# A change to a kernel

A Trainium2 kernel in Tile. Each change is traced through the code before it is run; then its result is given, and at the end why.

## The inputs

From the reference program:

~~~python
kernel_name = 'mk_seq_preln_d2_jaxref_r4_1a75cc'
~~~

The reference program's inputs, by name, type and shape:

~~~text
L0_attn_x: float32 [2, 1024, 1024]
L0_attn_wq: float32 [1024, 1024]
L0_attn_wk: float32 [1024, 256]
L0_attn_wv: float32 [1024, 256]
L0_attn_wo: float32 [1024, 1024]
L0_ffn_W_res: float32 [16, 1024]
L0_ffn_W_pre: float32 [4, 1024]
L0_ffn_W_post: float32 [4, 1024]
L0_ffn_H_res_base: float32 [4, 4]
L0_ffn_H_pre_base: float32 [4]
L0_ffn_H_post_base: float32 [4]
L0_ffn_gate: float32 [1]
L0_ffn_W_branch: float32 [256, 256]
L1_attn_Wq: float32 [1024, 1024]
L1_attn_Wk: float32 [1024, 256]
L1_attn_Wv: float32 [1024, 256]
L1_attn_Wo: float32 [1024, 1024]
L1_ffn_W_base: float32 [1024, 1024]
L1_ffn_b_base: float32 [1024]
L1_ffn_W_gate: float32 [8, 1024]
L1_ffn_W_thr: float32 [1024]
L1_ffn_b_thr: float32 [1]
L1_ffn_A_w: float32 [8, 16, 1024]
L1_ffn_B_w: float32 [8, 1024, 16]
~~~

## The kernel

This version passes the check below. Lines that stand in the diff are not repeated here, as marked.

~~~python
from contextlib import ExitStack
import concourse.bass as bass
import concourse.tile as tile
from concourse import mybir
# ... lines 5 to 10 stand in the diff
PSUM = bass.MemoryType.PSUM
DRAM = bass.MemoryType.DRAM
B, S, D = 2, 1024, 1024
P = 128
NC = D // P
NT = S // P
TB = 256
NB = S // TB
TPB = TB // P
HD = 32
SCALE = 1.0 / 32.0**0.5
NS, C = 4, 256
ITERS = 50
INV_TAU = 10.0
RMS_EPS = 1.1920929e-07
LN_EPS = 1e-5
# ... lines 27 to 50 stand in the diff
    ps_s = pool("ps_s", 2, space=PSUM)
    ps_t = pool("ps_t", 2, space=PSUM)
    ps_a = pool("ps_a", 2, space=PSUM)
# ... lines 54 to 63 stand in the diff
    nc.gpsimd.memset(ln_eps, LN_EPS)
# ... lines 65 to 78 stand in the diff
        nc.scalar.activation(dst, lg, AF.Exp, scale=-0.5)
    def ln_stats(mr, x):
        st = small.tile([P, 2, nc.vector.BN_STATS_DIM], FP, name="st")
        for h in range(2):
            nc.vector.bn_stats(st[:, h, :], x[:, h * 512 : (h + 1) * 512])
        mv = small.tile([P, 2], FP, name="mv")
        nc.vector.bn_aggr(mv, st.rearrange("p h s -> p (h s)"))
# ... lines 86 to 266 stand in the diff
            )
        nc.vector.tensor_copy(lg[:, t, :], ps[:, :24])
    def mix_weights(mrs, lg):
        ms = sinkp.tile([P, NT], FP, name="ms")
        nc.vector.tensor_tensor(ms, mrs[:, :, 1], mrs[:, :, 1], ALU.mult)
        nc.vector.tensor_tensor(ms, ms, mrs[:, :, 2], ALU.mult)
        rms = sinkp.tile([P, NT], FP, name="rms")
        rsqrt(rms, ms, rms_eps)
        nc.vector.tensor_tensor(lg, lg, rms.unsqueeze(2).to_broadcast([P, NT, 24]), ALU.mult)
        nc.vector.tensor_tensor(lg, lg, base.unsqueeze(1).to_broadcast([P, NT, 24]), ALU.add)
        pph = sinkp.tile([P, NT * 2, 4], FP, name="pph")
        red = sinkp.tile([P, NT * 2], FP, name="red")
        red_b = red.unsqueeze(2).to_broadcast([P, NT * 2, 4])
        nc.vector.tensor_copy(pph.rearrange("p (t k) n -> p t (k n)", k=2), lg[:, :, 16:24])
        nc.vector.tensor_reduce(red, pph, AX.X, ALU.max)
        nc.vector.tensor_tensor(pph, pph, red_b, ALU.subtract)
        nc.scalar.activation(pph, pph, AF.Exp)
        nc.vector.tensor_reduce(red, pph, AX.X, ALU.add)
        nc.vector.reciprocal(red, red)
        nc.vector.tensor_tensor(pph, pph, red_b, ALU.mult)
        lz = sinkp.tile([P, NT, NS, NS], FP, name="lz")
        ex = sinkp.tile([P, NT, NS, NS], FP, name="ex")
        sm = sinkp.tile([P, NT, NS], FP, name="sm")
# ... lines 290 to 303 stand in the diff
                nc.scalar.activation(ex, lz, AF.Exp)
                nc.vector.tensor_reduce(sm, ev, AX.X, ALU.add)
                nc.scalar.activation(sm, sm, AF.Ln)
                nc.vector.tensor_tensor(lv, lv, sb, ALU.subtract)
        hres = sinkp.tile([P, NT, NS * NS], FP, name="hres")
        nc.scalar.activation(hres, lz.rearrange("p t i j -> p t (i j)"), AF.Exp)
        nc.vector.tensor_scalar(hres, hres, g_res, None, ALU.mult)
        hd = hres[:, :, 0 : NS * NS : NS + 1]
# ... lines 312 to 318 stand in the diff
            nc.vector.scalar_tensor_tensor(
                xpre, z[:, n * C : (n + 1) * C], pph[:, t, 0, n : n + 1], xpre,
# ... lines 321 to 327 stand in the diff
                ps[:, :C], xpT[:, c, :], wbr[:, c, :], start=(c == 0), stop=(c == 1)
            )
        y = mixp.tile([P, C], FP, name="y")
# ... lines 331 to 407 stand in the diff
            gs = small.tile([P, 2], FP, name="gs")
            nc.scalar.activation(ge, gl[:, :NE], AF.Exp, bias=gm, accum_out=gs[:, 0:1])
            nc.scalar.activation(gs[:, 1:2], gl[:, NE : NE + 1], AF.Exp, bias=nbthr, scale=-1.0)
            nc.vector.tensor_scalar(gs[:, 1:2], gs[:, 1:2], 1.0, None, ALU.add)
            gr = small.tile([P, 2], FP, name="gr")
# ... lines 413 to 421 stand in the diff
            wz = small.tile([P, 1], FP, name="wz")
            nc.vector.tensor_scalar(wz, ws, 0.0, None, ALU.is_equal)
            nc.vector.tensor_tensor(ws, ws, wz, ALU.add)
            nc.vector.reciprocal(ws, ws)
# ... lines 426 to 457 stand in the diff
    from concourse.bass_utils import run_bass_kernel_spmd
    g = {k: np.asarray(v) for k, v in inputs.items()}
# ... lines 460 to 479 stand in the diff
    arrays["bthr"] = g["L1_ffn_b_thr"].reshape(1, 1)
    arrays = {f"in_{k}": np.ascontiguousarray(v) for k, v in arrays.items()}
    nc = bacc.Bacc("TRN2", target_bir_lowering=False, num_devices=1)
    args = {
        k[3:]: nc.dram_tensor(k, v.shape, mybir.dt.from_np(v.dtype), kind="ExternalInput").ap()
        for k, v in arrays.items()
    }
    out = nc.dram_tensor("out_dram", (B * S, D), FP, kind="ExternalOutput").ap()
    with tile.TileContext(nc) as tc:
        kernel_body(tc, args, out)
    r = run_bass_kernel_spmd(nc, [arrays], core_ids=[0])
    return r.results[0]["out_dram"].reshape(B, S, D)
~~~

## The check

Each version is built for the chip and then run in the instruction-level simulator with its race detector on. The run must end, and the outputs must be finite and agree with the reference within bounds. A version can fail by a data race, a semaphore race, a deadlock, NaN or inf, wrong values, a read of memory that it has not written, or a refusal by the build. The simulator fills memory that was never written with NaN and refuses most reads of bytes that still belong to an earlier tile. Tile gives a tile its slot at its first write; tiles of one tag take their slots in the order in which the code first writes them, while other ready work may be reordered; a deadlock over slots is found when the kernel is built. The race detector takes semaphore waits and drains, with what follows from them, as order. Queue order serves between TensorE's matmuls and transposes, except in the row-tile case below; on another engine it does not order a compute instruction's write after an earlier compute instruction's read, whatever the distance. It also counts as data races, when nothing orders them, two engines on one PSUM bank and 32-partition quadrant, reads included; two matmuls from different row tiles of one tiling mode into one bank and quadrant; and two Pool instructions in which different Q7 cores both read or both write the same 16 partitions, the cores being counted from each operand's start partition. A wait on an engine's compute instruction covers its earlier compute instructions. Most reads of SBUF or PSUM bytes last written under another tensor's name are refused, padding included.

## Change 1, to the kernel above

~~~diff
--- before.py
+++ after.py
@@ -5,6 +5,8 @@
 from concourse._compat import with_exitstack
 from concourse.masks import make_identity
 FP = mybir.dt.float32
+FPR = mybir.dt.float32r
+BF = mybir.dt.bfloat16
 AF = mybir.ActivationFunctionType
 ALU = mybir.AluOpType
 AX = mybir.AxisListType
@@ -27,24 +29,24 @@
 NE, R = 8, 16
 MAX_THR = 0.125
 LORA_SCALE = 2.0
-MASKED = 1e30
+MASKED = -1e30
+FW = (384, 384, 394)
 @with_exitstack
 def kernel_body(ctx: ExitStack, tc: tile.TileContext, a: dict, out: bass.AP):
     nc = tc.nc
     def pool(name, bufs, **kw):
         return ctx.enter_context(tc.tile_pool(name=name, bufs=bufs, **kw))
     const = pool("const", 1)
-    wp = pool("w", 1)
-    tabp = pool("tab", 2)
-    kvp = pool("kv", 1)
-    xp = pool("x", 5)
-    actp = pool("act", 1)
-    ropep = pool("rope", 2)
+    wp = pool("w", 24)
+    rp = pool("r", 6)
+    ep = pool("e", 10)
+    op = pool("o", 4)
+    vp = pool("v", 2)
+    xp = pool("x", 4)
     zp = pool("z", 2)
-    pp = pool("p", 5)
-    ptp = pool("pt", 3)
-    otp = pool("ot", 1)
-    mixp = pool("mix", 2)
+    tabp = pool("tab", 1)
+    vst = pool("vst", 2)
+    mixp = pool("mix", 1)
     sinkp = pool("sink", 2)
     small = pool("small", 4)
     dram = pool("dram", 1, space=DRAM)
@@ -54,10 +56,12 @@
     nc.scalar.preload_act_table_set("natural_log_exp_and_others")
     ident = const.tile([P, P], FP)
     make_identity(nc, ident)
-    cmask = const.tile([P, P], FP)
+    ident_r = const.tile([P, P], FPR)
+    nc.vector.tensor_copy(ident_r, ident)
+    cmask = const.tile([P, S], BF)
     nc.gpsimd.memset(cmask, 0.0)
     nc.gpsimd.affine_select(
-        out=cmask, in_=cmask, compare_op=ALU.is_ge, fill=MASKED, base=0,
+        out=cmask[:, S - P :], in_=cmask[:, S - P :], compare_op=ALU.is_ge, fill=MASKED, base=0,
         pattern=[[-1, P]], channel_multiplier=1,
     )
     ln_eps = const.tile([P, 1], FP)
@@ -65,14 +69,10 @@
     rms_eps = const.tile([P, 1], FP)
     nc.gpsimd.memset(rms_eps, RMS_EPS)
     x1_d = [dram.tile([S, D], FP, name=f"x1_{b}") for b in range(B)]
+    x2_d = [dram.tile([S, D], FP, name=f"x2_{b}") for b in range(B)]
     x3_d = [dram.tile([S, D], FP, name=f"x3_{b}") for b in range(B)]
-    copies = [0]
-    def evacuate(dst, src):
-        copies[0] += 1
-        if copies[0] % 2:
-            nc.vector.tensor_copy(dst, src)
-        else:
-            nc.scalar.copy(dst, src)
+    def dma(dst, src):
+        nc.sync.dma_start(dst.bitcast(FP), src.bitcast(FP))
     def rsqrt(dst, src, eps):
         lg = small.tile(list(dst.shape), FP, name="rsq")
         nc.scalar.activation(lg, src, AF.Ln, bias=eps)
@@ -86,181 +86,236 @@
         rsqrt(mr[:, 1:2], mv[:, 1:2], ln_eps)
         nc.vector.tensor_copy(mr[:, 0:1], mv[:, 0:1])
         nc.vector.tensor_copy(mr[:, 2:3], mv[:, 1:2])
-    def normed(x, mr):
+    def normed(eng, x, mr):
         z = zp.tile([P, D], FP, name="z")
-        nc.vector.tensor_scalar(z, x, mr[:, 0:1], mr[:, 1:2], ALU.subtract, ALU.mult)
+        eng.tensor_scalar(z, x, mr[:, 0:1], mr[:, 1:2], ALU.subtract, ALU.mult)
         return z
-    def transposed(dst, src, n):
-        for g in range(0, n, 4):
-            m = min(4, n - g)
-            tp = ps_t.tile([P, 4, P], FP, name="tp")
-            for i in range(m):
-                nc.tensor.transpose(tp[:, i, :], src[:, (g + i) * P : (g + i + 1) * P], ident)
-            evacuate(dst[:, g : g + m, :], tp[:, :m, :])
-    def load_attention(n):
-        w = {}
-        w["wq"] = wp.tile([P, NC, D], FP, name=f"wq{n}", tag="wbig0")
-        w["wk"] = wp.tile([P, NC, 256], FP, name=f"wk{n}", tag="wsmall0")
-        w["wv"] = wp.tile([P, NC, 256], FP, name=f"wv{n}", tag="wsmall1")
-        w["wo"] = wp.tile([P, NC, D], FP, name=f"wo{n}", tag="wbig1")
-        w["perm"] = const.tile([P, P], FP, name=f"perm{n}")
-        w["n"] = n
-        nc.gpsimd.dma_start(w["perm"], a[f"perm{n}"])
-        for k in ("wq", "wk", "wv", "wo"):
-            src = a[f"{k}{n}"].rearrange("(c p) m -> p c m", p=P)
-            for c in range(0, NC, 2):
-                nc.gpsimd.dma_start(w[k][:, c : c + 2, :], src[:, c : c + 2, :])
-        return w
-    def attention_block(w, kv, blk, xs):
-        kT, v = kv
-        n = w["n"]
-        xT = actp.tile([P, NC, TB], FP, name="xT")
+    def transposed(src, g):
+        tp = ps_t.tile([P, 4, P], FP, name="tp", tag="t")
+        for i in range(4):
+            nc.tensor.transpose(tp[:, i, :], src[:, (4 * g + i) * P : (4 * g + i + 1) * P], ident)
+        return tp
+    def split(hi, lo, src, eng):
+        nc.scalar.copy(hi, src)
+        eng.tensor_tensor(lo, src, hi.bitcast(FP), ALU.subtract)
+    def three(mm, wh, wl, xh, xl, first, last):
+        mm(wh, xh, first, False)
+        mm(wh, xl, False, False)
+        mm(wl, xh, False, last)
+    def load_split(name, rows, c0, c1, hi, lo, k):
+        raw = xp.tile([P, D], FP, name="raw", tag="x")
+        nc.sync.dma_start(raw[:, : c1 - c0], a[name][rows, c0:c1])
+        nc.vector.tensor_copy(hi, raw[:, : c1 - c0])
+        (nc.gpsimd if k % 3 == 2 else nc.vector).tensor_tensor(
+            lo, raw[:, : c1 - c0], hi.bitcast(FP), ALU.subtract
+        )
+    def wtile(name):
+        return wp.tile([P, D], FPR, name=name, tag="w")
+    def chunk(c):
+        return slice(c * P, (c + 1) * P)
+    def load_projections(n):
+        kv, q = [], []
+        for c in range(NC):
+            w = wtile("wkv").rearrange("p (k m) -> p k m", k=2)
+            load_split(f"wkv{n}", chunk(c), 0, 512, w[:, 0, :], w[:, 1, :], c)
+            kv.append((w[:, 0, :], w[:, 1, :]))
+        for c in range(NC):
+            w = wtile("wqh"), wtile("wql")
+            load_split(f"wq{n}", chunk(c), 0, D, w[0], w[1], c)
+            q.append(w)
+        return q, kv
+    def load_square(name):
+        ws = []
+        for c in range(NC):
+            w = wtile("woh"), wtile("wol")
+            load_split(name, chunk(c), 0, D, w[0], w[1], c)
+            ws.append(w)
+        return ws
+    def project_block(n, weights, b, blk, xs, qd, kd, vd):
+        wq, wkv = weights
+        tok = slice(blk * TB, (blk + 1) * TB)
+        zh = [rp.tile([P, 4, TB], FPR, name=f"zh{g}", tag="r") for g in range(2)]
+        zl = [rp.tile([P, 4, TB], FPR, name=f"zl{g}", tag="r") for g in range(2)]
         for i, xt in enumerate(xs):
             mr = small.tile([P, 3], FP, name="mr")
             ln_stats(mr, xt)
-            transposed(xT[:, :, i * P : (i + 1) * P], normed(xt, mr), NC)
+            z = normed(nc.gpsimd, xt, mr)
+            for g in range(2):
+                cols = slice(i * P, (i + 1) * P)
+                split(zh[g][:, :, cols], zl[g][:, :, cols], transposed(z, g), nc.vector)
         cos = tabp.tile([P, TB], FP, name="cos")
-        sin = tabp.tile([P, TB], FP, name="sin")
-        nc.sync.dma_start(cos, a[f"cos{n}"][:, blk * TB : (blk + 1) * TB])
-        nc.sync.dma_start(sin, a[f"sin{n}"][:, blk * TB : (blk + 1) * TB])
+        sin = tabp.tile([P, 2, TB], FP, name="sin")
+        nc.sync.dma_start(cos, a["cos"][:, tok])
+        nc.sync.dma_start(sin, a["sin"].rearrange("p (h t) -> p h t", h=2)[:, :, tok])
         cos_b = cos.unsqueeze(1).to_broadcast([P, 2, TB])
-        sin_b = sin.unsqueeze(1).to_broadcast([P, 2, TB])
-        qT = actp.tile([P, NC, TB], FP, name="qT")
-        def project(wt, c0, dst, scale):
-            ps = ps_s.tile([P, 2, 2, TB], FP, name="ps_qk", tag="s")
-            for i in range(2):
+        def rotated(ws, c0):
+            ps = ps_s.tile([P, 2, TB], FP, name="ps_qk", tag="s")
+            for h in range(2):
+                cols = slice(c0 + h * P, c0 + (h + 1) * P)
                 for c in range(NC):
-                    nc.tensor.matmul(
-                        ps[:, 0, i, :],
-                        wt[:, c, (c0 + i) * P : (c0 + i + 1) * P],
-                        xT[:, c, :],
-                        start=(c == 0),
-                        stop=(c == NC - 1),
-                    )
-            raw = ropep.tile([P, 2, TB], FP, name="raw")
-            nc.scalar.activation(raw, ps[:, 0], AF.Copy, scale=scale)
-            nc.tensor.matmul(
-                ps[:, 1].rearrange("p i t -> p (i t)"), w["perm"],
-                raw.rearrange("p i t -> p (i t)"), start=True, stop=True,
-            )
-            tmp = ropep.tile([P, 2, TB], FP, name="tmp")
-            nc.vector.tensor_tensor(tmp, ps[:, 1], sin_b, ALU.mult)
-            nc.gpsimd.tensor_tensor(raw, raw, cos_b, ALU.mult)
-            nc.gpsimd.tensor_tensor(dst, raw, tmp, ALU.add)
-        project(w["wk"], 0, kT[:, :, blk * TB : (blk + 1) * TB], 1.0)
+                    three(
+                        lambda w, x, s0, s1: nc.tensor.matmul(ps[:, h, :], w, x, start=s0, stop=s1),
+                        ws[c][0][:, cols], ws[c][1][:, cols],
+                        zh[c // 4][:, c % 4, :], zl[c // 4][:, c % 4, :], c == 0, c == NC - 1,
+                    )
+            y = ep.tile([P, 2, TB], FP, name="y", tag="e")
+            w = ep.tile([P, 2, TB], FP, name="yw", tag="e")
+            nc.vector.tensor_tensor(y, ps, cos_b, ALU.mult)
+            for h in range(2):
+                nc.vector.tensor_tensor(w[:, h, :], ps[:, 1 - h, :], sin[:, h, :], ALU.mult)
+            nc.gpsimd.tensor_tensor(y, y, w, ALU.add)
+            hi = ep.tile([P, 2, TB], FPR, name="yh", tag="e")
+            lo = ep.tile([P, 2, TB], FPR, name="yl", tag="e")
+            split(hi, lo, y, nc.vector)
+            return hi, lo
+        for part, y in enumerate(rotated(wkv, 0)):
+            dma(kd[part, :, :, :, tok].rearrange("f i h t -> (i h) f t"), y)
         for i in range(TPB):
             ps = ps_a.tile([P, 512], FP, name="ps_v", tag="a")
+            cols = slice(i * P, (i + 1) * P)
             for c in range(NC):
-                nc.tensor.matmul(
-                    ps[:, :256], xT[:, c, i * P : (i + 1) * P], w["wv"][:, c, :],
-                    start=(c == 0), stop=(c == NC - 1),
+                three(
+                    lambda x, w, s0, s1: nc.tensor.matmul(ps[:, :256], x, w, start=s0, stop=s1),
+                    zh[c // 4][:, c % 4, cols], zl[c // 4][:, c % 4, cols],
+                    wkv[c][0][:, 256:512], wkv[c][1][:, 256:512], c == 0, c == NC - 1,
                 )
-            evacuate(v[:, blk * TPB + i, :], ps[:, :256])
-        for c0 in range(0, NC, 2):
-            project(w["wq"], c0, qT[:, c0 : c0 + 2, :], -SCALE)
-        for i, xt in enumerate(xs):
+            v = vst.tile([P, 256], FP, name="v")
+            nc.scalar.copy(v, ps[:, :256])
             t = blk * TPB + i
+            nc.sync.dma_start(vd[t * P : (t + 1) * P, :], v)
+        for hp in range(4):
+            for part, y in enumerate(rotated(wq, hp * 256)):
+                for i in range(TPB):
+                    dma(
+                        qd[blk * TPB + i][hp, part].rearrange("f i h t -> (i h) f t"),
+                        y[:, :, i * P : (i + 1) * P],
+                    )
+    def attend(n, wo, b, qd, kd, vd, x_src, finish):
+        ks = []
+        for g in range(8):
+            k = wtile("ks")
+            for p0, part in ((0, 0), (32, 0), (64, 1)):
+                dma(k[p0 : p0 + 32, :], kd[part, :, :, g, :].rearrange("f i t -> (f i) t"))
+            nc.gpsimd.memset(k[96:98, :].bitcast(FP), 1.0)
+            ks.append(k)
+        v = []
+        for half in range(2):
+            vt = vp.tile([P, 4, 256], FP, name="vt")
+            nc.sync.dma_start(
+                vt, vd[half * 512 : (half + 1) * 512, :].rearrange("(k p) m -> p k m", p=P)
+            )
+            v.append(vt)
+        def statistics(t, ga):
             L = (t + 1) * P
+            qs = []
+            for e in range(2):
+                q = rp.tile([P, 8, P], FPR, name="qs", tag="r")
+                src = qd[t][ga * 2 + e].rearrange("k f i h t -> (k f i) h t")
+                dma(q[0:64], src)
+                dma(q[64:96], src[0:32])
+                qs.append(q)
+            nm = small.tile([P, 16], FP, name="nm")
+            den = small.tile([P, 16], FP, name="den")
             nh = 2 if L <= 512 else 1
-            oT = otp.tile([P, 2, 4, P], FP, name="oT")
-            for ga in range(2):
-                acc = ps_a.tile([P, 4, P], FP, name="acc", tag="a")
+            for h0 in range(0, 16, nh):
+                sc = ps_s.tile([P, nh, 1024 // nh], FP, name="sc", tag="s")
+                for h in range(nh):
+                    hh = h0 + h
+                    for k0 in range(0, L, 512):
+                        k1 = max(min(L, k0 + 512), k0 + 256)
+                        nc.tensor.matmul(
+                            sc[:, h, k0:k1], qs[hh // 8][0:96, hh % 8, :],
+                            ks[ga * 4 + hh // 4][0:96, k0:k1], start=True, stop=True,
+                        )
+                for h in range(nh):
+                    hh = h0 + h
+                    nc.vector.tensor_tensor_reduce(
+                        out=sc[:, h, :L], in0=sc[:, h, :L], in1=cmask[:, S - L :], scale=-SCALE,
+                        scalar=3e38, op0=ALU.add, op1=ALU.min, accum_out=nm[:, hh : hh + 1],
+                    )
+                    nc.scalar.activation(
+                        sc[:, h, :L], sc[:, h, :L], AF.Exp, scale=-1.0,
+                        bias=nm[:, hh : hh + 1], accum_out=den[:, hh : hh + 1],
+                    )
+            nc.scalar.activation(den, den, AF.Ln)
+            nc.vector.tensor_tensor(nm, nm, den, ALU.subtract)
+            nc.vector.tensor_scalar(nm, nm, 1.0 / SCALE, None, ALU.mult)
+            sh = small.tile([P, 2, 16], FPR, name="sh")
+            split(sh[:, 0, :], sh[:, 1, :], nm, nc.vector)
+            tp = ps_t.tile([P, P], FPR, name="tp_sh", tag="t")
+            nc.tensor.transpose(tp[:32, :], sh.rearrange("p k h -> p (k h)"), ident_r)
+            rows = vst.tile([32, P], FPR, name="rows")
+            nc.vector.tensor_copy(rows, tp[:32, :])
+            for part in range(2):
+                for e in range(2):
+                    r0 = part * 16 + e * 8
+                    dma(qs[e][96 + part : 97 + part], rows[r0 : r0 + 8, :])
+            return qs
+        def weighted(t, ga, qs):
+            acc = ps_a.tile([P, 4 * P], FP, name="acc", tag="a")
+            for kb in range(t + 1):
+                pts = []
                 for j in range(4):
-                    rows = slice(32 * j, 32 * j + 32)
-                    nm = small.tile([P, 4], FP, name="nm")
-                    den = small.tile([P, 4], FP, name="den")
-                    probs = []
-                    for r0 in range(0, 4, nh):
-                        sc = ps_s.tile([P, nh, 1024 // nh], FP, name="sc", tag="s")
-                        for h in range(nh):
-                            for k0 in range(0, L, 512):
-                                k1 = min(L, k0 + 512)
-                                nc.tensor.matmul(
-                                    sc[:, h, k0:k1],
-                                    qT[rows, ga * 4 + r0 + h, i * P : (i + 1) * P],
-                                    kT[rows, ga, k0:k1],
-                                    start=True,
-                                    stop=True,
-                                )
-                        diag = sc[:, :, L - P : L]
-                        nc.vector.tensor_tensor(
-                            diag, diag, cmask.unsqueeze(1).to_broadcast([P, nh, P]), ALU.add
+                    st = ps_t.tile([P, 4, P], FP, name="st", tag="t")
+                    nc.tensor.matmul(
+                        st, ks[ga * 4 + j][0:98, kb * P : (kb + 1) * P],
+                        qs[j // 2][0:98, (j % 2) * 4 : (j % 2) * 4 + 4, :],
+                        start=True, stop=True,
+                    )
+                    pt = ep.tile([P, 4, P], FP, name="pt", tag="e")
+                    nc.scalar.activation(pt, st, AF.Exp, scale=SCALE)
+                    if kb == t:
+                        nc.gpsimd.affine_select(
+                            out=pt, in_=pt, compare_op=ALU.is_ge, fill=0.0, base=0,
+                            pattern=[[0, 4], [1, P]], channel_multiplier=-1,
                         )
-                        nc.vector.tensor_reduce(
-                            nm[:, r0 : r0 + nh], sc[:, :, :L], AX.X, ALU.min
-                        )
-                        for h in range(nh):
-                            pr = pp.tile([P, S], FP, name="pr")
-                            nc.scalar.activation(
-                                pr[:, :L], sc[:, h, :L], AF.Exp,
-                                bias=nm[:, r0 + h : r0 + h + 1], scale=-1.0,
-                                accum_out=den[:, r0 + h : r0 + h + 1],
-                            )
-                            probs.append(pr)
-                    rden = small.tile([P, 4], FP, name="rden")
-                    nc.vector.reciprocal(rden, den)
-                    for r in range(4):
-                        nc.gpsimd.tensor_scalar(
-                            probs[r][:, :L], probs[r][:, :L], rden[:, r : r + 1], 1.0,
-                            ALU.mult, ALU.mult,
-                        )
+                    pts.append(pt)
+                def value(j):
                     g = ga * 4 + j
-                    for kb in range(t + 1):
-                        tp = ps_t.tile([P, 4, P], FP, name="tp")
-                        for r in range(4):
-                            nc.tensor.transpose(
-                                tp[:, r, :], probs[r][:, kb * P : (kb + 1) * P], ident
-                            )
-                        pT = ptp.tile([P, 4, P], FP, name="pT")
-                        evacuate(pT, tp)
-                        nc.tensor.matmul(
-                            acc[rows].rearrange("p r q -> p (r q)"),
-                            v[:, kb, g * HD : (g + 1) * HD],
-                            pT.rearrange("p r q -> p (r q)"),
-                            start=(kb == 0),
-                            stop=(kb == t),
-                        )
-                evacuate(oT[:, ga], acc)
+                    return nc.tensor.matmul(
+                        acc[32 * j : 32 * j + 32, :],
+                        v[kb // 4][:, kb % 4, g * HD : (g + 1) * HD],
+                        pts[j].rearrange("p r q -> p (r q)"), start=(kb == 0), stop=(kb == t),
+                    )
+                last = value(3)
+                with tc.issue_after(last.ins):
+                    for j in range(3):
+                        value(j)
+            oh = op.tile([P, 4, P], FPR, name="oh", tag="o")
+            ol = op.tile([P, 4, P], FPR, name="ol", tag="o")
+            split(oh, ol, acc.rearrange("p (r q) -> p r q", r=4), nc.vector)
+            return oh, ol
+        units = [(t, ga) for t in range(NT) for ga in range(2)]
+        qs = statistics(*units[0])
+        os = []
+        for u, (t, ga) in enumerate(units):
+            nxt = statistics(*units[u + 1]) if u + 1 < len(units) else None
+            os.append(weighted(t, ga, qs))
+            qs = nxt
+            if ga == 0:
+                continue
+            xt = xp.tile([P, D], FP, name="xo", tag="x")
+            nc.sync.dma_start(xt, x_src[t * P : (t + 1) * P, :])
             for half in range(2):
                 cols = slice(half * 512, half * 512 + 512)
                 ps = ps_a.tile([P, 512], FP, name="ps_o", tag="a")
                 for c in range(NC):
-                    nc.tensor.matmul(
-                        ps, oT[:, c // 4, c % 4, :], w["wo"][:, c, cols],
-                        start=(c == 0), stop=(c == NC - 1),
+                    three(
+                        lambda x, w, s0, s1: nc.tensor.matmul(ps, x, w, start=s0, stop=s1),
+                        os[c // 4][0][:, c % 4, :], os[c // 4][1][:, c % 4, :],
+                        wo[c][0][:, cols], wo[c][1][:, cols], c == 0, c == NC - 1,
                     )
                 nc.vector.tensor_tensor(xt[:, cols], ps, xt[:, cols], ALU.add)
-    def load_x(src, blk):
-        xs = []
-        for i in range(TPB):
-            xt = xp.tile([P, D], FP, name="xt")
-            t0 = (blk * TPB + i) * P
-            nc.sync.dma_start(xt, src[t0 : t0 + P, :])
-            xs.append(xt)
-        return xs
-    x_in = [a["x"][b * S : (b + 1) * S, :] for b in range(B)]
-    first = load_x(x_in[0], 0)
-    w0 = load_attention(0)
-    wcat = const.tile([P, NC, 24], FP)
-    nc.gpsimd.dma_start(wcat, a["wcat"].rearrange("(c p) m -> p c m", p=P))
-    wbr = const.tile([P, 2, C], FP)
-    nc.gpsimd.dma_start(wbr, a["wbranch"].rearrange("(c p) m -> p c m", p=P))
-    base = const.tile([P, 24], FP)
-    nc.gpsimd.dma_start(base, a["hbase"].to_broadcast([P, 24]))
-    gate = const.tile([P, 1], FP)
-    nc.gpsimd.dma_start(gate, a["gate"].to_broadcast([P, 1]))
-    g_res = const.tile([P, 1], FP)
-    g_one = const.tile([P, 1], FP)
-    nc.scalar.activation(g_res, gate, AF.Exp, scale=-1.0)
-    nc.vector.tensor_scalar(g_res, g_res, 1.0, None, ALU.add)
-    nc.vector.reciprocal(g_res, g_res)
-    nc.vector.tensor_scalar(g_one, g_res, -1.0, 1.0, ALU.mult, ALU.add)
+            os = []
+            finish(t, xt)
     def mix_logits(xt, mrs, lg, t):
         mr = mrs[:, t, :]
         ln_stats(mr, xt)
-        zT = actp.tile([P, NC, P], FP, name="zT")
-        transposed(zT, normed(xt, mr), NC)
-        ps = ps_a.tile([P, 512], FP, name="ps_l", tag="a")
+        z = normed(nc.gpsimd, xt, mr)
+        zT = zp.tile([P, NC, P], FP, name="zT", tag="z")
+        for g in range(2):
+            nc.scalar.copy(zT[:, 4 * g : 4 * g + 4, :], transposed(z, g))
+        ps = ps_t.tile([P, 512], FP, name="ps_l", tag="t")
         for c in range(NC):
             nc.tensor.matmul(
                 ps[:, :24], zT[:, c, :], wcat[:, c, :], start=(c == 0), stop=(c == NC - 1)
@@ -290,14 +345,11 @@
         nc.vector.tensor_scalar(
             lz.rearrange("p t i j -> p t (i j)"), lg[:, :, 0:16], INV_TAU, None, ALU.mult
         )
-        by_row = (lz, ex, sm.unsqueeze(3).to_broadcast([P, NT, NS, NS]))
-        by_col = (
-            lz.rearrange("p t i j -> p t j i"),
-            ex.rearrange("p t i j -> p t j i"),
-            sm.unsqueeze(3).to_broadcast([P, NT, NS, NS]),
-        )
+        sb = sm.unsqueeze(3).to_broadcast([P, NT, NS, NS])
+        by_row = (lz, ex)
+        by_col = (lz.rearrange("p t i j -> p t j i"), ex.rearrange("p t i j -> p t j i"))
         for it in range(ITERS):
-            for lv, ev, sb in (by_row, by_col):
+            for lv, ev in (by_row, by_col):
                 if it == 0:
                     nc.vector.tensor_reduce(sm, lv, AX.X, ALU.max)
                     nc.vector.tensor_tensor(lv, lv, sb, ALU.subtract)
@@ -312,7 +364,7 @@
         nc.vector.tensor_scalar(hd, hd, g_one, None, ALU.add)
         return hres, pph.rearrange("p (t k) n -> p t k n", k=2)
     def mix(xt, t, mrs, hres, pph):
-        z = normed(xt, mrs[:, t, :])
+        z = normed(nc.gpsimd, xt, mrs[:, t, :])
         xpre = mixp.tile([P, C], FP, name="xpre")
         nc.vector.tensor_scalar(xpre, z[:, 0:C], pph[:, t, 0, 0:1], None, ALU.mult)
         for n in range(1, NS):
@@ -321,7 +373,10 @@
                 ALU.mult, ALU.add,
             )
         xpT = mixp.tile([P, 2, P], FP, name="xpT")
-        transposed(xpT, xpre, 2)
+        tp = ps_t.tile([P, 2, P], FP, name="tp_y", tag="t")
+        for c in range(2):
+            nc.tensor.transpose(tp[:, c, :], xpre[:, c * P : (c + 1) * P], ident)
+        nc.scalar.copy(xpT, tp)
         ps = ps_a.tile([P, 512], FP, name="ps_y", tag="a")
         for c in range(2):
             nc.tensor.matmul(
@@ -331,77 +386,117 @@
         nc.scalar.copy(y, ps[:, :C])
         for i in range(NS):
             xi = xt[:, i * C : (i + 1) * C]
+            eng = nc.gpsimd if i == NS - 1 else nc.vector
             for j in range(NS):
-                nc.vector.scalar_tensor_tensor(
+                eng.scalar_tensor_tensor(
                     xi, z[:, j * C : (j + 1) * C], hres[:, t, NS * i + j : NS * i + j + 1], xi,
                     ALU.mult, ALU.add,
                 )
-            nc.vector.scalar_tensor_tensor(
+            eng.scalar_tensor_tensor(
                 xi, y, pph[:, t, 1, i : i + 1], xi, ALU.mult, ALU.add
             )
+    def scratch(n, b):
+        qd = [dram.tile([4, 2, 2, 16, 8, P], FPR, name=f"q{n}_{b}_{t}") for t in range(NT)]
+        kd = dram.tile([2, 2, 16, 8, S], FPR, name=f"k{n}_{b}")
+        vd = dram.tile([S, 256], FP, name=f"v{n}_{b}")
+        return qd, kd, vd
+    def load_x(src, t):
+        xt = xp.tile([P, D], FP, name="xt", tag="x")
+        nc.sync.dma_start(xt, src[t * P : (t + 1) * P, :])
+        return xt
+    x_in = [a["x"][b * S : (b + 1) * S, :] for b in range(B)]
+    w0 = load_projections(0)
+    wcat = const.tile([P, NC, 24], FP)
+    nc.sync.dma_start(wcat, a["wcat"].rearrange("(c p) m -> p c m", p=P))
+    wbr = const.tile([P, 2, C], FP)
+    nc.sync.dma_start(wbr, a["wbranch"].rearrange("(c p) m -> p c m", p=P))
+    base = const.tile([P, 24], FP)
+    nc.gpsimd.dma_start(base, a["hbase"].to_broadcast([P, 24]))
+    gate = const.tile([P, 1], FP)
+    nc.gpsimd.dma_start(gate, a["gate"].to_broadcast([P, 1]))
+    g_res = const.tile([P, 1], FP)
+    g_one = const.tile([P, 1], FP)
+    nc.scalar.activation(g_res, gate, AF.Exp, scale=-1.0)
+    nc.vector.tensor_scalar(g_res, g_res, 1.0, None, ALU.add)
+    nc.vector.reciprocal(g_res, g_res)
+    nc.vector.tensor_scalar(g_one, g_res, -1.0, 1.0, ALU.mult, ALU.add)
+    kept = [scratch(0, b) for b in range(B)]
+    for b in range(B):
+        for blk in range(NB):
+            xs = [load_x(x_in[b], blk * TPB + i) for i in range(TPB)]
+            project_block(0, w0, b, blk, xs, *kept[b])
+    wo = load_square("wo0")
     mixing = []
     for b in range(B):
-        kT = kvp.tile([P, 2, S], FP, name="kT")
-        v = kvp.tile([P, NT, 256], FP, name="v")
         mrs = sinkp.tile([P, NT, 3], FP, name="mrs")
         lg = sinkp.tile([P, NT, 24], FP, name="lg")
+        def finish(t, xt):
+            nc.sync.dma_start(x1_d[b][t * P : (t + 1) * P, :], xt)
+            mix_logits(xt, mrs, lg, t)
+        attend(0, wo, b, *kept[b], x_in[b], finish)
+        mixing.append((mrs, *mix_weights(mrs, lg)))
+    w1 = load_projections(1)
+    kept = [scratch(1, b) for b in range(B)]
+    for b in range(B):
         for blk in range(NB):
-            xs = first if (b, blk) == (0, 0) else load_x(x_in[b], blk)
-            attention_block(w0, (kT, v), blk, xs)
-            for i, xt in enumerate(xs):
+            xs = []
+            for i in range(TPB):
                 t = blk * TPB + i
-                nc.sync.dma_start(x1_d[b][t * P : (t + 1) * P, :], xt)
-                mix_logits(xt, mrs, lg, t)
-        mixing.append((mrs, *mix_weights(mrs, lg)))
-    w1 = load_attention(1)
+                xt = load_x(x1_d[b], t)
+                mix(xt, t, *mixing[b])
+                nc.sync.dma_start(x2_d[b][t * P : (t + 1) * P, :], xt)
+                xs.append(xt)
+            project_block(1, w1, b, blk, xs, *kept[b])
+    wo = load_square("wo1")
     for b in range(B):
-        kT = kvp.tile([P, 2, S], FP, name="kT")
-        v = kvp.tile([P, NT, 256], FP, name="v")
-        for blk in range(NB):
-            xs = load_x(x1_d[b], blk)
-            for i, xt in enumerate(xs):
-                mix(xt, blk * TPB + i, *mixing[b])
-            attention_block(w1, (kT, v), blk, xs)
-            for i, xt in enumerate(xs):
-                t = blk * TPB + i
-                nc.sync.dma_start(x3_d[b][t * P : (t + 1) * P, :], xt)
-    wb = wp.tile([P, NC, D], FP, name="wb", tag="wbig0")
-    wsrc = a["wbase"].rearrange("(c p) m -> p c m", p=P)
-    for c in range(0, NC, 2):
-        nc.gpsimd.dma_start(wb[:, c : c + 2, :], wsrc[:, c : c + 2, :])
-    NA = NE * R
-    wa = wp.tile([P, NC, NA + NE + 1], FP, name="wa", tag="wsmall0")
-    nc.gpsimd.dma_start(wa, a["wa"].rearrange("(c p) m -> p c m", p=P))
-    bb = wp.tile([P, 2, D], FP, name="bb", tag="wsmall1")
-    nc.gpsimd.dma_start(bb[:, 0, :], a["bw"])
-    nc.gpsimd.dma_start(bb[:, 1, :], a["bbase"].to_broadcast([P, D]))
+        def finish(t, xt):
+            nc.sync.dma_start(x3_d[b][t * P : (t + 1) * P, :], xt)
+        attend(1, wo, b, *kept[b], x2_d[b], finish)
+    f0, f1, f2 = FW
+    wf = []
+    for c in range(NC):
+        hi, lo, two = wtile("wfh"), wtile("wfl"), wtile("wf2")
+        two = two[:, : 2 * f2].rearrange("p (k m) -> p k m", k=2)
+        load_split("wf", chunk(c), 0, f0 + f1, hi[:, : f0 + f1], lo[:, : f0 + f1], c)
+        load_split("wf", chunk(c), f0 + f1, f0 + f1 + f2, two[:, 0, :], two[:, 1, :], c)
+        wf.append([
+            (hi[:, 0:f0], lo[:, 0:f0]),
+            (hi[:, f0 : f0 + f1], lo[:, f0 : f0 + f1]),
+            (two[:, 0, :], two[:, 1, :]),
+        ])
+    bw = [rp.tile([P, D], FPR, name=f"bw{k}", tag="r") for k in range(2)]
+    load_split("bw", slice(0, P), 0, D, bw[0], bw[1], 0)
+    bb = vp.tile([P, D], FP, name="bb", tag="vt")
+    nc.gpsimd.dma_start(bb, a["bbase"].to_broadcast([P, D]))
     nbthr = const.tile([P, 1], FP)
     nc.gpsimd.dma_start(nbthr, a["bthr"].to_broadcast([P, 1]))
     nc.vector.tensor_scalar(nbthr, nbthr, -1.0, None, ALU.mult)
+    NA = NE * R
+    nb2 = D - f0 - f1
     for b in range(B):
         for t in range(NT):
-            xt = xp.tile([P, D], FP, name="xt")
-            nc.sync.dma_start(xt, x3_d[b][t * P : (t + 1) * P, :])
+            xt = load_x(x3_d[b], t)
             mr = small.tile([P, 3], FP, name="mr")
             ln_stats(mr, xt)
-            zT = actp.tile([P, NC, P], FP, name="zT")
-            transposed(zT, normed(xt, mr), NC)
-            nc.gpsimd.tensor_tensor(xt, xt, bb[:, 1, :], ALU.add)
-            h = ps_a.tile([P, 512], FP, name="ps_h", tag="a")
-            for c in range(NC):
-                nc.tensor.matmul(
-                    h[:, : NA + NE + 1], zT[:, c, :], wa[:, c, :],
-                    start=(c == 0), stop=(c == NC - 1),
-                )
-            po = ps_s.tile([P, 2, 512], FP, name="po", tag="s")
-            for half in range(2):
+            z = normed(nc.gpsimd, xt, mr)
+            zh = rp.tile([P, NC, P], FPR, name="fzh", tag="r")
+            zl = rp.tile([P, NC, P], FPR, name="fzl", tag="r")
+            for g in range(2):
+                cs = slice(4 * g, 4 * g + 4)
+                split(zh[:, cs, :], zl[:, cs, :], transposed(z, g), nc.vector)
+            nc.gpsimd.tensor_tensor(xt, xt, bb, ALU.add)
+            p01 = ps_s.tile([P, 2, 512], FP, name="p01", tag="s")
+            p2 = ps_a.tile([P, 512], FP, name="p2", tag="a")
+            outs = [p01[:, 0, :f0], p01[:, 1, :f1], p2[:, :f2]]
+            for m in (2, 0, 1):
                 for c in range(NC):
-                    nc.tensor.matmul(
-                        po[:, half, :], zT[:, c, :], wb[:, c, half * 512 : half * 512 + 512],
-                        start=(c == 0), stop=False,
-                    )
+                    three(
+                        lambda x, w, s0, s1: nc.tensor.matmul(outs[m], x, w, start=s0, stop=s1),
+                        zh[:, c, :], zl[:, c, :], *wf[c][m], c == 0, False,
+                    )
+            h = p2[:, nb2 : nb2 + NA]
             gl = small.tile([P, NE + 1], FP, name="gl")
-            nc.vector.tensor_copy(gl, h[:, NA : NA + NE + 1])
+            nc.vector.tensor_copy(gl, p2[:, nb2 + NA : nb2 + NA + NE + 1])
             gm = small.tile([P, 1], FP, name="gm")
             nc.vector.tensor_reduce(gm, gl[:, :NE], AX.X, ALU.max, negate=True)
             ge = small.tile([P, NE], FP, name="ge")
@@ -413,9 +508,7 @@
             nc.vector.reciprocal(gr, gs)
             nc.vector.tensor_scalar(gr[:, 1:2], gr[:, 1:2], MAX_THR, None, ALU.mult)
             we = small.tile([P, NE], FP, name="we")
-            nc.vector.tensor_scalar(
-                we, ge, gr[:, 0:1], gr[:, 1:2], ALU.mult, ALU.subtract
-            )
+            nc.vector.tensor_scalar(we, ge, gr[:, 0:1], gr[:, 1:2], ALU.mult, ALU.subtract)
             nc.vector.tensor_scalar(we, we, 0.0, None, ALU.max)
             ws = small.tile([P, 1], FP, name="ws")
             nc.vector.tensor_reduce(ws, we, AX.X, ALU.add)
@@ -426,32 +519,30 @@
             nc.vector.tensor_scalar(we, we, ws, LORA_SCALE, ALU.mult, ALU.mult)
             hw = mixp.tile([P, NE, R], FP, name="hw")
             nc.vector.tensor_tensor(
-                hw, h[:, :NA].rearrange("p (e r) -> p e r", r=R),
+                hw, h.rearrange("p (e r) -> p e r", r=R),
                 we.unsqueeze(2).to_broadcast([P, NE, R]), ALU.mult,
             )
-            hwT = mixp.tile([P, 1, P], FP, name="hwT")
-            transposed(hwT, hw.rearrange("p e r -> p (e r)"), 1)
-            for half in range(2):
-                nc.tensor.matmul(
-                    po[:, half, :], hwT[:, 0, :], bb[:, 0, half * 512 : half * 512 + 512],
-                    start=False, stop=True,
+            tp = ps_t.tile([P, P], FP, name="tp_h", tag="t")
+            nc.tensor.transpose(tp, hw.rearrange("p e r -> p (e r)"), ident)
+            hT = mixp.tile([P, 2, P], FPR, name="hT")
+            split(hT[:, 0, :], hT[:, 1, :], tp, nc.vector)
+            for m, (c0, n) in enumerate(((0, f0), (f0, f1), (f0 + f1, nb2))):
+                three(
+                    lambda x, w, s0, s1: nc.tensor.matmul(outs[m][:, :n], x, w, start=s0, stop=s1),
+                    hT[:, 0, :], hT[:, 1, :], bw[0][:, c0 : c0 + n], bw[1][:, c0 : c0 + n],
+                    False, True,
                 )
-            nc.vector.tensor_tensor(xt, po.rearrange("p h m -> p (h m)"), xt, ALU.add)
+                xc = xt[:, c0 : c0 + n]
+                nc.vector.tensor_tensor(xc, outs[m][:, :n], xc, ALU.add)
             t0 = b * S + t * P
             nc.sync.dma_start(out[t0 : t0 + P, :], xt)
-def _rope_tables(half_split):
+def _rope_tables():
     import numpy as np
     freqs = (1.0 / np.float32(10000.0) ** (np.arange(0, HD, 2, dtype=np.float32) / HD)).astype(np.float32)
     ang = np.outer(np.arange(S, dtype=np.float32), freqs).astype(np.float32)
-    d = np.arange(P) % HD
-    pair = d % (HD // 2) if half_split else d // 2
-    second = d >= HD // 2 if half_split else d % 2 == 1
-    cos = np.cos(ang)[:, pair].T
-    sin = np.sin(ang)[:, pair].T * np.where(second, 1.0, -1.0)[:, None]
-    partner = np.arange(P) ^ (HD // 2 if half_split else 1)
-    perm = np.zeros((P, P), np.float32)
-    perm[partner, np.arange(P)] = 1.0
-    return (np.ascontiguousarray(m, dtype=np.float32) for m in (cos, sin, perm))
+    pair = np.arange(P) // 8
+    cos, sin = np.cos(ang)[:, pair].T, np.sin(ang)[:, pair].T
+    return cos.astype(np.float32), np.concatenate([-sin, sin], axis=1).astype(np.float32)
 def kernel(**inputs):
     import numpy as np
     import concourse.bacc as bacc
@@ -460,20 +551,23 @@
     arrays = {"x": g["L0_attn_x"].reshape(B * S, D)}
     names = ({"wq": "L0_attn_wq", "wk": "L0_attn_wk", "wv": "L0_attn_wv", "wo": "L0_attn_wo"},
              {"wq": "L1_attn_Wq", "wk": "L1_attn_Wk", "wv": "L1_attn_Wv", "wo": "L1_attn_Wo"})
+    def paired(w, n):
+        w = w.reshape(D, -1, 8, *((16, 2) if n == 0 else (2, 16)))
+        return w.transpose(0, 1, 4, 3, 2) if n == 0 else w.transpose(0, 1, 3, 4, 2)
     for n, of in enumerate(names):
-        arrays[f"wq{n}"] = g[of["wq"]].reshape(D, 2, 4, 4, HD).transpose(0, 1, 3, 2, 4).reshape(D, D)
+        arrays[f"wq{n}"] = paired(g[of["wq"]], n).reshape(D, D)
+        arrays[f"wkv{n}"] = np.concatenate([paired(g[of["wk"]], n).reshape(D, 256), g[of["wv"]]], axis=1)
         arrays[f"wo{n}"] = g[of["wo"]].reshape(2, 4, 4, HD, D).transpose(0, 2, 1, 3, 4).reshape(D, D)
-        arrays[f"wk{n}"], arrays[f"wv{n}"] = g[of["wk"]], g[of["wv"]]
-        arrays[f"cos{n}"], arrays[f"sin{n}"], arrays[f"perm{n}"] = _rope_tables(n == 1)
+    arrays["cos"], arrays["sin"] = _rope_tables()
     arrays["wcat"] = np.concatenate([g["L0_ffn_W_res"], g["L0_ffn_W_pre"], g["L0_ffn_W_post"]]).T
     arrays["hbase"] = np.concatenate(
         [g["L0_ffn_H_res_base"].reshape(-1), g["L0_ffn_H_pre_base"], g["L0_ffn_H_post_base"]]
     )[None]
     arrays["gate"] = g["L0_ffn_gate"].reshape(1, 1)
     arrays["wbranch"] = g["L0_ffn_W_branch"]
-    arrays["wbase"] = g["L1_ffn_W_base"].T
-    arrays["wa"] = np.concatenate(
-        [g["L1_ffn_A_w"].reshape(NE * R, D), g["L1_ffn_W_gate"], g["L1_ffn_W_thr"][None]]
+    arrays["wf"] = np.concatenate(
+        [g["L1_ffn_W_base"], g["L1_ffn_A_w"].reshape(NE * R, D), g["L1_ffn_W_gate"],
+         g["L1_ffn_W_thr"][None], np.zeros((1, D), np.float32)]
     ).T
     arrays["bw"] = g["L1_ffn_B_w"].transpose(0, 2, 1).reshape(NE * R, D)
     arrays["bbase"] = g["L1_ffn_b_base"].reshape(1, D)
~~~

### Trace

1. The hunks, in order.
- `FPR` (float32r) and `BF` are added; `MASKED` becomes -1e30; `FW = (384, 384, 394)`.
- SBUF pools are redrawn: `w` 24, `r` 6, `e` 10, `o` 4, `v` 2, `x` 4, `z` 2, `tab` 1, `vst` 2, `mix` 1.
- `ident_r` is new; `cmask` becomes `[P, S]` bf16; `x2_d` and the bitcasting `dma` are new.
- `split`, `three` and `load_split` form hi/lo products; `project_block` stores q, k, v in DRAM; `attend` reloads them, with `statistics` and `weighted`; PSUM tags `s`, `t`, `a`.
- `normed` moves to `nc.gpsimd`; the last stream of `mix` moves to `nc.gpsimd.scalar_tensor_tensor`.
- The last layer uses the merged `wf`, with `p01`, `p2`.
- The host reorders the columns of wq and wk and shares the rope tables.

2. SBUF bytes per partition. `w` 24×4096 = 98304; `r` 6×4096 = 24576; `e` 10×2048 = 20480; `o` 8192; `v` 8192; `x` 16384; `z` 8192; `tab` 3072; `vst` 2×(1024+512) = 3072; `mix` 1024×4+512 = 4608. `const` holds 512+512+2048+768+2048+96 and seven small tiles, about 6200. `sink` is about 2×3100, `small` about 4×800. The sum is near 210700. The Trainium skill, "SBUF — State Buffer", gives about 208 KiB usable, 212992 bytes. The margin is about 2 KiB; the sum is not exact. PSUM: `s` 2×2 banks, `t` 2, `a` 2, exactly 8.

3. Slots of `w`. `load_projections` takes 8+16 = 24. `load_square` takes 16 as these are released after the last `project_block`, and `ks` takes 8. For b = 1 the eight new `ks` wait only on the `ks` of b = 0, whose readers need nothing later. `wf` takes 3×8 = 24. No cycle forms.

4. Slots of `r`, `e`, `o`, `z`, `x`. `project_block` holds 4 of 6 `r`; `attend` holds `qs` and `nxt`, 4; the last layer holds 2 `bw` plus 2 per tile. `weighted` holds 4 `pt` of 10. `os` needs exactly 4 `o` tiles. `z` is now the tag of both `z` and `zT`: two live in `mix_logits`, two slots. In layer 1, `xs` holds 2 of 4 `x`. `bb` takes tag `vt` after `attend` ends. All fit.

5. Unwritten bytes in `statistics`. At t = 0, L = 128 and `k1 = max(128, 256)` = 256, inside `sc` of width 512; `ks` is loaded over all of S. At t = 4, L = 640: second chunk 512:768 of 1024. At t = 7: 512:1024. Only `[:L]` is read. q rows 0:64 hold hi, lo and rows 64:96 hold hi; k rows are hi, hi, lo. The product is hi·hi + lo·hi + hi·lo. Rows 96:98 of q come from `rows` before `weighted` reads 0:98; rows 96:98 of k come from the memset, under the same tile name.

6. The softmax values. `out = (s + mask)·(-SCALE)`, masked entries become large and positive, `nm` = -SCALE·max. The Exp gives exp(SCALE·s - SCALE·max). Then `nm = (nm - ln den)/SCALE`, so `pt` = exp(SCALE·s)/Σ. `cmask[:, S - L:]` puts the triangle on the last 128 columns. Does a masked diagonal entry overflow before `affine_select` zeroes it? That needs a masked score 88 above the log-sum, which normed inputs make unlikely. In `pt` the partition is the key and `q - k >= 0` is kept. Head `hh` of `ga` is 16ga+hh, its group `ga*4 + hh//4`; `qs[j//2]` columns `(j%2)*4` match group j. Rope: partition (i, h) has pair `p // 8`; half 0 gets `ps[:, 1]·(-sin)`, half 1 gets `ps[:, 0]·sin`, correct for both layouts of `paired`.

7. PSUM ordering. `st`, `sc` and `acc` matmuls start at row 0; the `acc` groups sit in four separate quadrants, each with its own start flag at kb = 0. In the last layer `p01[:, 0]`, `p01[:, 1]` and `p2` are separate banks, each opened by `c == 0`. `p2` is read mid-group by VectorE, then columns 0:256 accumulate on set bits; `nb2` = 256 and 256+128+9 = 393 ≤ 394. Tile orders these engine pairs.

8. Pool neighbours. The removed `raw`/`probs` Pool lines go with their tiles. New Pool work: `memset(k[96:98])` for eight `g` in a row, each a write starting at partition 96. Counting cores from the operand's start partition, each uses the first core on partitions 96–97, so the eight agree with each other. The other Pool writes start at partition 0, where partitions 96–111 belong to core 6, among them `normed` writing `z`, the `lo` of `load_split` at `k % 3 == 2`, `affine_select` on `pt`, and the add into `y`. By the check's wording, such a write and a `k[96:98]` memset are two Pool instructions in which different cores write the same 16 partitions.

9. Is that pair ordered? In layer 0 the order written is `load_square("wo0")`, with Pool subtracts into `wol` at c = 2 and c = 5, then the memsets. The memset of `ks[0]` depends on its slot's release, and so on TensorE reads of the projection weights. The subtract at c = 5 waits on its DMA and VectorE copy. The Trainium skill, "GPSIMD Engine Reference", states that consecutive Pool instructions form no barrier between cores. No printed line puts a wait there. Whether the rule needs the same bytes is not stated; for the same bytes, slot reuse gives a release wait. The pair is therefore a possible report, not a certain one.

10. Operand legality, met at build, before any run. `scalar_tensor_tensor` on `nc.gpsimd` is new: the Trainium skill does not say whether Pool has it. All Pool operands are in SBUF. float32r tiles are filled through `bitcast(FP)` by SP DMAs and a memset, which avoids the cast that the Trainium skill, "DMA: Bandwidth & Descriptors", limits to GpSimd. The last DMA of `statistics` pairs `qs[e][96 + part : 97 + part]`, shape [1, 8, 128], with `rows[r0 : r0 + 8, :]`, shape [8, 128]: 1024 elements each, unequal shapes. `lo` is written as float32r by a subtract, `tp_sh` is a float32r transpose of 4-byte elements. `tensor_tensor_reduce` has one PSUM input and one bf16 input. None is shown illegal; each stays open.

11. Weighing. No fault is certain on the printed lines: slots, indices and arithmetic close. Open items in order met: build matters of step 10 and the thin space margin of step 2; then the Pool pair of step 9; then precision of the split. The riskiest new access at run time is `memset(k[96:98, :])`, whose bytes are ordered by the slot release and by the later matmul's dependency on the tile. The many hand-placed bitcasts and exact counts are consistent with each other, and the forecast is a pass with moderate confidence.

Verdict before the run: it passes the check (chance of passing: 57 in 100).

### Result

The version was refused by the build.

~~~text
ValueError: I-12360: Engine Pool is invalid for TensorScalarPtr instruction. Must be DVE. A scalar_tensor_tensor runs only on the Vector engine (DVE), and the compiler refuses the program. Use nc.vector.scalar_tensor_tensor
  line 583, in kernel: kernel_body(tc, args, out)
  line 446, in kernel_body: mix(xt, t, *mixing[b])
  line 391, in mix: eng.scalar_tensor_tensor(
~~~

## Trying a fix

Step 10 left this open: the message now refuses `eng.scalar_tensor_tensor` on Pool. `eng = nc.gpsimd if i == NS - 1 else nc.vector` picks Pool for `i` = 3, reaching both calls. Setting `eng` to `nc.vector` mends both; the `xpre` call already uses it.

~~~diff
--- before.py
+++ after.py
@@ -387,5 +387,5 @@
         for i in range(NS):
             xi = xt[:, i * C : (i + 1) * C]
-            eng = nc.gpsimd if i == NS - 1 else nc.vector
+            eng = nc.vector
             for j in range(NS):
                 eng.scalar_tensor_tensor(
~~~

Both calls in the loop of `mix` now go to VectorE for every `i`, as in the kernel before the change, with the same operands and no new tile, so the space totals stay. The build had already gone through both projections and `attend` of layer 0. Still hidden may be a fault in the last layer, the thin SBUF margin, a slot deadlock, a Pool pair or the float32r precision. A pass is more likely than not. Chance of passing: 71 in 100.

The patched version stopped with an error in the simulator.

~~~text
RuntimeError: Attempt to read from psum tensor p2_23610 but that data is in the middle of an accumulation group. 
~~~

### A second try, on top of the first

The first fault is gone: the build passes, and a fault that it hid shows in the last layer. VectorE reads `p2` inside an open accumulation group. The line `*wf[c][m], c == 0, False,` gives `three` a false `last` for all NC chunks, so no matmul of `m` = 2 carries a stop before `gl` is copied from columns 384 to 392 and `hw` reads `h`, columns 256 to 383. Step 7 saw the read and let it stand. The later low-rank matmuls carry the stop, but need `hw` first. The change brought this in by merging these columns with base columns; before it, `h` had its own stopped group. A repair can stop group 2 before the reads. Its base part is then added to `xt` first, and the low-rank product opens a fresh group. `p01` is read only after its stop.

~~~diff
--- before.py
+++ after.py
@@ -493,5 +493,5 @@
                     three(
                         lambda x, w, s0, s1: nc.tensor.matmul(outs[m], x, w, start=s0, stop=s1),
-                        zh[:, c, :], zl[:, c, :], *wf[c][m], c == 0, False,
+                        zh[:, c, :], zl[:, c, :], *wf[c][m], c == 0, m == 2 and c == NC - 1,
                     )
             h = p2[:, nb2 : nb2 + NA]
@@ -528,10 +528,12 @@
             split(hT[:, 0, :], hT[:, 1, :], tp, nc.vector)
             for m, (c0, n) in enumerate(((0, f0), (f0, f1), (f0 + f1, nb2))):
+                xc = xt[:, c0 : c0 + n]
+                if m == 2:
+                    nc.vector.tensor_tensor(xc, outs[m][:, :n], xc, ALU.add)
                 three(
                     lambda x, w, s0, s1: nc.tensor.matmul(outs[m][:, :n], x, w, start=s0, stop=s1),
                     hT[:, 0, :], hT[:, 1, :], bw[0][:, c0 : c0 + n], bw[1][:, c0 : c0 + n],
-                    False, True,
+                    m == 2, True,
                 )
-                xc = xt[:, c0 : c0 + n]
                 nc.vector.tensor_tensor(xc, outs[m][:, :n], xc, ALU.add)
             t0 = b * S + t * P
~~~

Group 2 now stops over all 394 columns before any read. The fresh start in its bank comes after `h`, `gl` and the base columns have been read, and Tile orders that write behind those reads, so the cleared bits lose nothing. `xt` gets base and low-rank parts in two adds, with no new tile or space. The run already reached the last layer; the remaining risk is a race report or the final values. Chance of passing: 82 in 100.

The patched version passed the check.

The check passes, so both faults are cured for the check; the patched version was not run on a chip. In the first forecast, the projections that the build had gone through are those of layer 0: `project_block(1, ...)` stands after `mix`. Given up are the Pool stream of `mix` for `i` = 3 and, for `m` = 2, the adding of the low-rank part onto the base part in PSUM; `normed` in `mix` stays on Pool. Whether the stop alone would do was not run.

## Why change 1 failed

The build's own message decides the first refusal: a `scalar_tensor_tensor` is taken on the Vector engine only. Before the change every printed one stood on `nc.vector`.

The second refusal rests on the simulator's rule that elements of an open accumulation group are not read. The Trainium skill, "PSUM — Partial Sum Buffer", says that hardware allows a synchronised read of a partial sum in mid-group, and that the stop flag has no observable effect there. This second objection is thus the checker's, and the added stop cures it for the check.

On a chip. The build refuses this version, so no program exists and nothing reaches a chip.

The trace in hindsight. Step 10 asked whether Pool has `scalar_tensor_tensor` and closed with "None is shown illegal; each stays open." Step 11 turned that open item into a pass. The one instruction kind moved to an engine that had not issued it in the printed lines deserved first rank, since a build refusal precedes any run.

Step 7 saw that `p2` "is read mid-group by VectorE" and asked only whether the bits and the engine order would hold. It did not ask whether the simulator takes a read before the stop; the second run refused it. Step 11 named `memset(k[96:98, :])` the riskiest new access at run time; the access that was refused is this read of `p2`.

Step 9's possible race was not reported: the patched version keeps `memset(k[96:98, :].bitcast(FP), 1.0)` and passes. Step 2's margin held too. Step 2 miscounted `const`: its six named sizes sum to 5984, plus six small tiles, not seven. Its figure for `sink` was also high: the ten tiles sum to 2912 bytes, not about 3100.

To carry over. When a change moves Vector work to `nc.gpsimd`, check each moved instruction kind against that engine; `scalar_tensor_tensor` builds only on the Vector engine. When it merges matmul outputs into one group, check that the group has stopped before any part of it is read: the simulator refuses an earlier read, although hardware allows a synchronised one.
